# A change to a kernel

A Trainium2 kernel in raw Bass. Each change is traced through the code before it is run; then its result is given, and at the end why.

## The inputs

From the reference program:

~~~python
kernel_name = 'mk_adj_resnorm_d4_adj_r2_b6daa0'
~~~

The reference program's inputs, by name, type and shape:

~~~text
x: float32 [32, 256, 384]
adj: bool [32, 256, 256]
L0_gnn_W: float32 [12, 384, 32]
L0_gnn_b: float32 [32]
L0_gnn_w_src: float32 [12, 32, 1]
L0_gnn_w_dst: float32 [12, 32, 1]
L0_gnn_H_w: float32 [384, 384]
L0_gnn_H_b: float32 [384]
L1_gnn_Wq: float32 [384, 384]
L1_gnn_bq: float32 [384]
L1_gnn_Wk: float32 [384, 384]
L1_gnn_bk: float32 [384]
L1_gnn_Wv: float32 [384, 384]
L1_gnn_bv: float32 [384]
L1_gnn_Wf: float32 [384, 384]
L1_gnn_bf: float32 [384]
L2_gnn_Wq: float32 [384, 384]
L2_gnn_bq: float32 [384]
L2_gnn_Wk: float32 [384, 384]
L2_gnn_bk: float32 [384]
L2_gnn_Wv: float32 [384, 384]
L2_gnn_bv: float32 [384]
L2_gnn_Wf: float32 [384, 384]
L2_gnn_bf: float32 [384]
L3_gnn_Wq: float32 [384, 384]
L3_gnn_bq: float32 [384]
L3_gnn_Wk: float32 [384, 384]
L3_gnn_bk: float32 [384]
L3_gnn_Wv: float32 [384, 384]
L3_gnn_bv: float32 [384]
L3_gnn_Wf: float32 [384, 384]
L3_gnn_bf: float32 [384]
~~~

## The kernel

This version passes the check below. Parts that the changes do not touch are left out, as marked.

~~~python
import concourse.bass as bass
from concourse import mybir
from contextlib import ExitStack
F32 = mybir.dt.float32
F32R = mybir.dt.float32r
BF16 = mybir.dt.bfloat16
U8 = mybir.dt.uint8
ALU = mybir.AluOpType
ACT = mybir.ActivationFunctionType
P = 128
B, N, D = 32, 256, 384
NT = N // P
DC = D // P
HALVES = B // 2
EPS = 1e-5
GAT_HEADS, GAT_DIM = 12, 32
HEADS, HEAD_DIM = 6, 64
LAYERS = 3
# ... lines 19 to 22 left out
def at(per_unit, half, u, n):
    return half * (2 * per_unit) + (u * per_unit + n + START)
# ... lines 25 to 27 left out
def f32(ap):
    return ap.bitcast(F32)
def g_every_slot(eng, slot):
    slot((0, 0), (0, 1), None)
# ... lines 32 to 55 stand in the diff
def product(pe, out, a, b, first=True, last=True):
    pe.matmul(out, a[1], b[0], start=first, stop=False)
    pe.matmul(out, a[0], b[1], start=False, stop=False)
    return pe.matmul(out, a[0], b[0], start=False, stop=last)
def network(nc, x, adj, gat_w, gat_sd, gat_b, gat_hb, att_w, att_b_col, att_b_row, ident_dram, sel_dram, y, turned_dram):
# ... lines 61 to 68 left out
    Q, K, V, O = range(4)
    with ExitStack() as ctx:
        def sb(name, shape, dt=F32, within=ctx):
            return within.enter_context(nc.sbuf_tensor(name, shape, dt))
        def sem(name):
            return ctx.enter_context(nc.semaphore(name))
        x_sb = [sb(f"x{p}", [P, NT, D]) for p in range(2)]
        adj_sb = [sb(f"adj{p}", [P, NT, N], U8) for p in range(2)]
        g_mask = [sb(f"g_mask{p}", [P, NT, N], F32R) for p in range(2)]
        ident = sb("identity", [P, P])
        half_neg = sb("half_neg", [P, NT])
        xt_hi, xt_lo = sb("xt_hi", [P, DC, N], F32R), sb("xt_lo", [P, DC, N], F32R)
        residual = [sb(f"residual{p}", [P, NT, D]) for p in range(2)]
        mix = sb("mix", [P, NT, D])
# ... lines 83 to 86 left out
        out_sb = [sb(f"out{p}", [P, NT, D]) for p in range(2)]
        bc, br = sb("bc", [P, LAYERS, 3, DC]), sb("br", [P, LAYERS, D])
# ... lines 89 to 106 left out
            g_hb_stage, g_hb_hi = sb("g_hb_stage", [P, D], F32, loading), sb("g_hb_hi", [P, D], F32R, loading)
# ... lines 108 to 118 stand in the diff
        mask = [sb(f"mask{p}", [P, NT, N]) for p in range(2)]
# ... lines 120 to 122 left out
        v_sb = [sb("v0", [P, NT, D])]
# ... lines 124 to 131 left out
        v_sb.append(sb("v1", [P, NT, D]))
# ... lines 133 to 135 left out
        ct_hi, ct_lo = [sb("ct_hi0", [P, DC, N], F32R)], [sb("ct_lo0", [P, DC, N], F32R)]
# ... lines 137 to 152 left out
        s_ps = [ctx.enter_context(nc.psum_tensor(f"s{i}", [P, NT, N], F32)) for i in range(2)]
        pt_ps = [ctx.enter_context(nc.psum_tensor(f"pt{i}", [P, NT, N], F32)) for i in range(2)]
        cx_ps = ctx.enter_context(nc.psum_tensor("cx", [P, 512], F32))
        pj_ps = [ctx.enter_context(nc.psum_tensor(f"pj{i}", [P, 512], F32)) for i in range(3)]
# ... lines 157 to 164 left out
        g_mask_ready, g_x_share, g_x_used = sem("g_mask_ready"), sem("g_x_share"), sem("g_x_used")
# ... lines 166 to 169 left out
        g_back_made, g_back_read = sem("g_back_made"), sem("g_back_read")
# ... lines 171 to 181 left out
        stored = [sem(f"stored{p}") for p in range(2)]
# ... lines 183 to 189 stand in the diff
        v_read = sem("v_read")
        back_made, back_read = sem("back_made"), sem("back_read")
        scores, maxed, exped = sem("scores"), sem("maxed"), sem("exped")
# ... lines 193 to 214 left out
        def g_pj_bank(k):
            return pj_ps[g_BANK[k]]
        def g_back_bank(half, t):
# ... lines 218 to 230 stand in the diff
        def turns(half, u, c):
# ... lines 232 to 235 left out
            return 16 * (half * 2 + u + 1) + START
# ... lines 237 to 246 stand in the diff
            return half * 64 + (u - samples_back) * 32 + 32 + START
        def scored(half, u, c):
            return at(HEADS, half, u, 2 * c + 2 - HEADS)
        def rows_of(s):
            return slice(s * HEAD_DIM, (s + 1) * HEAD_DIM)
        def samples(half, u):
# ... lines 253 to 259 stand in the diff
            def g_load(half, u):
                s = half * 2 + u
                sp.dma_start(x_sb[u][:, :, :], x[bass.ds(s, 1), :, :].rearrange("o (t p) d -> p (o t) d", p=P)).then_inc(g_x_loaded[u], 16)
                sp.dma_start(adj_sb[u][:, :, :], adj[bass.ds(s, 1), :, :].rearrange("o (t p) d -> p (o t) d", p=P)).then_inc(g_x_loaded[u], 16)
            def g_store(half, u):
                held(sp, g_ln_done, at(NT, half, u, NT), passed)
                sp.dma_start(y[bass.ds(half * 2 + u, 1), :, :].rearrange("o (t p) d -> p (o t) d", p=P), out_sb[u][:, :, :]).then_inc(g_stored[u], 16)
# ... lines 267 to 276 stand in the diff
                load(pair, u)
            def load_weights(layer):
                if layer >= 2:
                    held(sp, back_made, at(NT, (layer - 1) * HALVES - 1, 1, NT), passed)
                sp.dma_start(w_whole[layer % 2][:, :, :, :], att_w[bass.ds(layer, 1), :, :].rearrange("o p n -> p (o n)").rearrange("p (m c n) -> p m c n", m=4, c=DC)).then_inc(w_loaded, 16)
            def move(half, u, c):
# ... lines 283 to 289 stand in the diff
                sp.wait_ge(fetched[c], fetches(half, u) - 16)
                sp.dma_start(turned_dram[c].rearrange("b (r k) n -> (b r) (k n)", k=BLOCKS),
                             turned_sb[b][:, :, :].rearrange("p k n -> p (k n)")).then_inc(laid[b], 16)
            def fetch(half, u, c):
# ... lines 294 to 333 stand in the diff
            for m in range(2):
                sp.dma_start(g_w_stage[:, m], gat_w[:, m]).then_inc(g_w_loaded[m], 16)
            for tile, source in ((g_sel, sel_dram), (g_sd_stage, gat_sd), (g_hb_stage, gat_hb)):
                sp.dma_start(tile[:], source).then_inc(g_consts_loaded, 16)
# ... lines 338 to 355 left out
            sp.wait_ge(g_stored[0], 16 + START)
            load(*first)
            g_store(HALVES - 2, 1)
# ... lines 359 to 376 stand in the diff
        @block.gpsimd
        def _(pool):
# ... lines 379 to 432 left out
            def make_mask(half, u, prev):
                if prev:
                    pool.wait_ge(maxed, at(HEADS, *prev, HEADS))
                held(pool, x_loaded[u], half * 32 + 32, passed)
                pool.tensor_scalar(mask[u][:, :, :], adj_sb[u][:, :, :], -1.0, -NEG * HEAD_DIM ** 0.5, ALU.add, ALU.mult).then_inc(mask_ready, 1)
            def add_output_bias(half, u, layer):
                pool.wait_ge(pj_made, split_of(half, u, X[1]))
                pool.wait_ge(back_read, at(NT, half, u, -NT))
                for t in range(NT):
                    last = pool.tensor_tensor(residual[u][:, t, :], x_sb[u][:, t, :], br[:, layer, :], ALU.add)
                last.then_inc(x_biased, 1)
            def inverse_std(half, u, eps):
                held(pool, aggr, at(NT, half, u, NT), passed)
                pool.tensor_scalar(var[:, :], mv[:, :, 1], eps, None, ALU.add).then_inc(var_eps, 1)
                pool.wait_ge(var_eps, at(1, half, u, 1))
                pool.tensor_tensor(rstd[:, :], var[:, :], half_neg[:, :], ALU.pow).then_inc(rstd_done, 1)
            def layer_norm(half, u):
                if half == 0:
                    pool.wait_ge(g_stored[u], 16 * HALVES + START)
                pool.wait_ge(stored[u], half * 16 + START)
                held(pool, rstd_done, at(1, half, u, 1), passed)
                for t in range(NT):
                    pool.tensor_scalar(out_sb[u][:, t, :], mix[:, t, :], mv[:, t, 0:1], rstd[:, t:t + 1], ALU.subtract, ALU.mult).then_inc(ln_done, 1)
            def normalise(half, u, c):
# ... lines 457 to 462 left out
            def split_weights(layer, part):
                pool.wait_ge(w_loaded, 16 * layer + 16)
                m, c = divmod(part, DC)
                hi, lo, whole = w_hi[layer % 2][:, m, c, :], w_lo[layer % 2][:, m, c, :], w_whole[layer % 2][:, m, c, :]
# ... lines 467 to 495 stand in the diff
                g_total(*g_even)
                make_mask(*second, None)
                pool.wait_ge(g_summed, at(1, *g_even, 1))
                pool.wait_ge(bias_loaded, LAYERS * 32)
                add_output_bias(*first, 0)
                g_inverse_std(*g_even, 4 * EPS)
                g_layer_norm(*g_even)
                normalise(*first, 0)
# ... lines 504 to 514 stand in the diff
            g_slot(None, (0, 0), None)
# ... lines 516 to 518 left out
            for pair in range(HALVES - 1):
                g_slot((pair, 1), (pair + 1, 0), (pair, 0))
                if 2 * pair < PARTS:
                    split_weights(0, 2 * pair)
                g_slot((pair + 1, 0), (pair + 1, 1), (pair, 1))
# ... lines 524 to 531 stand in the diff
            for m in range(2):
                act.wait_ge(g_w_loaded[m], 16)
                act.activation(g_w_hi[:, m], g_w_stage[:, m], ACT.Identity).then_inc(g_w_hi_done, 1)
# ... lines 535 to 636 left out
# ... lines 637 to 658 stand in the diff
                act.wait_ge(turned, turns(half, u, h // 2 - 2))
                for t in range(NT):
                    last = act.activation(probs[:, (HEADS * u + h) % 4, t, :], logits[:, h % 2, t, :], ACT.Exp, scale=-1.0,
                                          bias=nmax[:, u, h, t:t + 1], accum_out=sums[:, u, h, t:t + 1])
                last.then_inc(exped, 1)
            def high_ct(half, u, c, layer):
# ... lines 665 to 699 stand in the diff
                g_even_pt(*g_even, 5)
# ... lines 701 to 726 left out
# ... lines 727 to 732 stand in the diff
                g_elu_exp(*g_even)
# ... lines 734 to 747 left out
# ... lines 748 to 768 stand in the diff
            def g_lo_of_step(half, u, k):
                ps = g_pj_bank(k)
                if k in g_COPY_STEPS:
                    hi, lo, first = (xt_hi, xt_lo, g_X) if k < g_H else (g_tt_hi, g_tt_lo, g_TT)
                    cols = slice((k - first) * P, (k - first + 1) * P)
# ... lines 774 to 875 left out
# ... lines 876 to 891 stand in the diff
                    dve.wait_ge(mask_ready, at(1, half, u, 1))
                dve.wait_ge(scores, at(HEADS, half, u, h + 1))
# ... lines 894 to 899 left out
            def low_ct(half, u, c, layer):
                dve.wait_ge(ct_hi_done, at(DC, half, u, c + 1))
                dve.scalar_tensor_tensor(ct_lo[u][:, c, :], cx_banks[c], bc[:, layer, V, c:c + 1], f32(ct_hi[u][:, c, :]),
                                         ALU.add, ALU.subtract).then_inc(ct_split, 1)
            def invert(half, u, c):
                dve.wait_ge(exped, at(HEADS, half, u, 2 * c + 2))
                dve.reciprocal(recs[:, u, 2 * c:2 * c + 2, :], sums[:, u, 2 * c:2 * c + 2, :]).then_inc(inverted, 1)
            def turn(half, u, c):
# ... lines 908 to 915 left out
            def add_back(half, u, t):
                if (half, u, t) == (0, 0, 0):
                    dve.wait_ge(g_ln_done, at(NT, *g_odd, NT))
# ... lines 919 to 925 stand in the diff
                    dve.bn_stats(stats[:, t, :], mix[:, t, :]).then_inc(bn, 1)
# ... lines 927 to 974 stand in the diff
                g_odd_pt(*g_even, 5)
# ... lines 976 to 986 left out
# ... lines 987 to 993 stand in the diff
                g_odd_pt(*g_odd, 2)
                g_divide(*g_even, 1)
# ... lines 996 to 1021 left out
                mask_and_max(*first, 5)
                g_elu_and_gate(*g_odd)
# ... lines 1024 to 1030 stand in the diff
            dve.wait_ge(g_w_hi_done, 1)
            dve.tensor_tensor(g_w_lo[:, 0], g_w_stage[:, 0], f32(g_w_hi[:, 0]), ALU.subtract).then_inc(g_w_split, 1)
# ... lines 1033 to 1043 left out
            dve.tensor_tensor(g_hb[32:64, :], g_hb_stage[32:64, :], f32(g_hb_hi[32:64, :]), ALU.subtract).then_inc(g_w_split, 1)
            for k in (g_TT, g_TT + 1, g_SD):
# ... lines 1046 to 1053 stand in the diff
            def g_transpose_x(half, u, t):
# ... lines 1055 to 1141 left out
            def g_slot(cur, nxt, prev):
# ... lines 1143 to 1196 left out
                    g_make_gate(*nxt, 1, (0, 1, 2))
# ... lines 1198 to 1264 stand in the diff
                pe.wait_ge(v_read, at(NT, half, u, NT))
                for kt in range(NT):
                    for s in range(2):
                        h = 2 * c + s
                        run = slice((2 * kt + s) * NT * BLOCK, (2 * kt + s + 1) * NT * BLOCK)
# ... lines 1270 to 1314 stand in the diff
                make_qk(*first, 0, 0)
# ... lines 1316 to 1330 left out
                make_v(*first, 1, 0)
# ... lines 1332 to 1360 stand in the diff
    from concourse.bass_utils import run_bass_kernel_spmd
# ... lines 1362 to 1366 left out
    for h in range(GAT_HEADS):
        rows = slice(h * GAT_DIM, (h + 1) * GAT_DIM)
# ... lines 1369 to 1395 left out
~~~

## The check

Each version is built for the chip and then run in the instruction-level simulator with its race detector on. The run must end, and the outputs must be finite and agree with the reference within bounds. A version can fail by a data race, a semaphore race, a deadlock, NaN or inf, wrong values, a read of memory that it has not written, or a refusal by the build. The simulator fills memory that was never written with NaN and refuses most reads of bytes that still belong to an earlier tile. The race detector takes semaphore waits and drains, with what follows from them, as order. Queue order serves between TensorE's matmuls and transposes, except in the row-tile case below; on another engine it does not order a compute instruction's write after an earlier compute instruction's read, whatever the distance. It also counts as data races, when nothing orders them, two engines on one PSUM bank and 32-partition quadrant, reads included; two matmuls from different row tiles of one tiling mode into one bank and quadrant; and two Pool instructions in which different Q7 cores both read or both write the same 16 partitions, the cores being counted from each operand's start partition. A wait on an engine's compute instruction covers its earlier compute instructions. Most reads of SBUF or PSUM bytes last written under another tensor's name are refused, padding included.

## Change 1, to the kernel above

~~~diff
--- before.py
+++ after.py
@@ -32,24 +32,13 @@
     for pair in range(HALVES - 1):
         slot((pair, 1), (pair + 1, 0), (pair, 0))
         slot((pair + 1, 0), (pair + 1, 1), (pair, 1))
-def every_slot_of_all_layers(eng, slot):
-    for layer in range(LAYERS):
-        begin, here = layer * HALVES, (layer, layer, layer)
-        for pair in range(HALVES - 1):
-            half = begin + pair
-            slot((half, 1), (half + 1, 0), (half, 0), here, opening=half == 0, part=2 * pair - 6)
-            slot((half + 1, 0), (half + 1, 1), (half, 1), here, part=2 * pair - 5)
-        last, then = begin + HALVES - 1, begin + HALVES
-        if layer + 1 < LAYERS:
-            slot((last, 1), (then, 0), (last, 0), (layer, layer + 1, layer))
-            slot((then, 0), (then, 1), (last, 1), (layer + 1, layer + 1, layer))
-    slot((last, 1), None, (last, 0), here)
-    slot(None, None, (last, 1), here)
-def before(sample):
-    if sample is None or sample == (0, 0):
-        return None
-    half, u = sample
-    return (half, 0) if u else (half - 1, 1)
+def every_slot_of_all_layers(slot, behind=3):
+    def sample(i):
+        return divmod(i, 2) if 0 <= i < LAYERS * B else None
+    for i in range(2, LAYERS * B + behind):
+        slot(*(sample(i - k) for k in range(behind + 1)))
+def layer_of(half):
+    return half // HALVES
 def held(eng, sem, value, passed):
     eng.wait_ge(sem, value)
     eng.sem_inc(passed, 1)
@@ -108,11 +97,10 @@
         w_hi.append(sb("w_hi0", [P, 4, DC, D], F32R))
         with ExitStack() as projecting:
             g_w_hi, g_w_lo = sb("g_w_hi", [P, 2, DC, D], F32R, projecting), sb("g_w_lo", [P, 2, DC, D], F32R, projecting)
-        stack = sb("stack", [P, DC, 2, 2, N], F32R)
-        k_lo = sb("k_lo", [P, DC, 2, N], F32R)
+        stack = sb("stack", [P, DC, 2, 3, N], F32R)
         with ExitStack() as projecting:
             g_tt_hi, g_tt_lo = sb("g_tt_hi", [P, DC, N], F32R, projecting), sb("g_tt_lo", [P, DC, N], F32R, projecting)
-        split = [sb(f"split{i}", [P, 3, N], F32R) for i in range(2)]
+        split = [sb(f"split{i}", [P, 4, N], F32R) for i in range(2)]
         with ExitStack() as projecting:
             g_sd_hi, g_sd_lo = sb("g_sd_hi", [P, DC, P], F32R, projecting), sb("g_sd_lo", [P, DC, P], F32R, projecting)
             g_hb, g_ones = sb("g_hb", [P, D], F32R, projecting), sb("g_ones", [P, P], F32R, projecting)
@@ -183,7 +171,7 @@
         bias_loaded, w_loaded = sem("bias_loaded"), sem("w_loaded")
         w_hi_done, w_split = sem("w_hi_done"), sem("w_split")
         mask_ready, x_biased = sem("mask_ready"), sem("x_biased")
-        k_lo_zeroed, owned, moved = sem("k_lo_zeroed"), sem("owned"), [sem(f"moved{c}") for c in range(DC)]
+        zeroed, owned, moved = sem("zeroed"), sem("owned"), [sem(f"moved{c}") for c in range(DC)]
         pj_made, v_made = sem("pj_made"), sem("v_made")
         pj_hi = sem("pj_hi")
         pj_read = sem("pj_read")
@@ -218,13 +206,13 @@
             return pj_ps[2 if half == HALVES - 1 else g_BACK_BANK[t]]
         X, QK = (0, 1), (2, 3, 4)
         HI_STEPS = len(X) + len(QK)
-        FIRST_ORDER = ("x0", "x1", "none", "qk0", "v0", "qk1", "v1", "qk2")
-        BANK_ORDER = ("x0", "x1", "qk0", "qk1", "v0", "v1", "qk2", "back0", "back1")
+        CROSSING_BANKS = (dict(x0=0, x1=1, qk0=1, v0=0, qk1=1, v1=0, qk2=1), dict(x0=0, x1=1, qk0=0, qk1=1, qk2=0))
+        BANK_ORDER = ("v0", "x0", "v1", "x1", "back0", "back1", "qk0", "qk1", "qk2")
         def split_of(half, u, k):
             return at(HI_STEPS, half, u, (X + QK).index(k) + 1)
-        def bank(half, what):
-            if half == 0 and what in FIRST_ORDER:
-                return pj_ps[FIRST_ORDER.index(what) % 2]
+        def bank(half, u, what):
+            if half == 0 and what in CROSSING_BANKS[u]:
+                return pj_ps[CROSSING_BANKS[u][what]]
             return pj_ps[BANK_ORDER.index(what) % 3]
         def turn_buffer(u, c):
             return (DC * u + c) % 2
@@ -237,10 +225,10 @@
         def tokens(pt):
             return pt.rearrange("p b (t q) -> p t b q", t=NT)
         PARTS = 4 * DC
-        K_HI, Q_LO, Q_HI = range(3)
+        Q_LO, Q_HI, K_HI, K_LO = range(4)
         def weights_split(layer):
             return PARTS * (layer + 1)
-        STACK_K, STACK_Q = range(2)
+        STACK_Q, STACK_K, STACK_K_LO = range(3)
         def split_slot(u, c):
             return split[(u + c) % 2]
         def moves_of(half, u, samples_back=0):
@@ -253,7 +241,7 @@
             return y[bass.ds(half * 2 + u, 1), :, :].rearrange("o (t p) d -> p (o t) d", p=P)
         first, second = (0, 0), (0, 1)
         g_even, g_odd = (HALVES - 1, 0), (HALVES - 1, 1)
-        end_sample = (LAYERS * HALVES - 1, 1)
+        end = LAYERS * HALVES - 1
         block = ctx.enter_context(nc.Block())
         @block.sync
         def _(sp):
@@ -267,10 +255,13 @@
             def load(pair, u):
                 sp.dma_start(x_sb[u][:, :, :], samples(pair, u)).then_inc(x_loaded[u], 16)
                 sp.dma_start(adj_sb[u][:, :, :], adj[bass.ds(pair * 2 + u, 1), :, :].rearrange("o (t p) d -> p (o t) d", p=P)).then_inc(x_loaded[u], 16)
-            def store(half, pair, u):
+            def store(half, u):
                 held(sp, ln_done, at(NT, half, u, NT), passed)
-                sp.dma_start(samples(pair, u), out_sb[u][:, :, :]).then_inc(stored[u], 16)
-            def load_again(half, u, pair):
+                sp.dma_start(samples(half % HALVES, u), out_sb[u][:, :, :]).then_inc(stored[u], 16)
+            def load_again(half, u):
+                if half == LAYERS * HALVES - 1:
+                    return
+                pair = (half + 1) % HALVES
                 held(sp, x_biased, at(1, half, u, 1), passed)
                 if half < HALVES - 1:
                     sp.wait_ge(g_stored[u], 16 * (pair + 1) + START)
@@ -283,7 +274,7 @@
                 held(sp, pj_read, split_of(half, u, QK[c]), passed)
                 held(sp, scores, scored(half, u, c), passed)
                 for s in range(2):
-                    sp.dma_start(f32(stack[rows_of(1 - s), c, s, :, :]), f32(split_slot(u, c)[rows_of(s), K_HI:Q_LO + 1, :])).then_inc(moved[c], 16)
+                    sp.dma_start(f32(stack[rows_of(1 - s), c, s, STACK_Q:STACK_K + 1, :]), f32(split_slot(u, c)[rows_of(s), Q_LO:K_HI + 1:2, :])).then_inc(moved[c], 16)
             def lay(half, u, c):
                 b = turn_buffer(u, c)
                 held(sp, turned, turns(half, u, c), passed)
@@ -294,40 +285,38 @@
                 sp.wait_ge(laid[turn_buffer(u, c)], landings(half, u, c))
                 held(sp, contexts, at(DC, half, u, c + 1 - DC), passed)
                 sp.dma_start(pt_sb[:, c, :, :], turned_dram[c].rearrange("b p n -> p b n")).then_inc(fetched[c], 16)
-            def sample(half, u, stored_pair, loaded_pair):
-                cur = before((half, u))
-                move(half, u, 0)
+            def slot(new, cur, prev, old, stored):
+                if cur:
+                    move(*cur, 2)
+                if prev:
+                    fetch(*prev, 0)
+                    lay(*prev, 1)
+                    fetch(*prev, 1)
+                if stored:
+                    store(*stored)
+                elif prev == first:
+                    g_store(*g_odd)
+                if cur:
+                    load_again(*cur)
+                if prev:
+                    lay(*prev, 2)
+                    fetch(*prev, 2)
+                if new:
+                    move(*new, 0)
                 if cur:
                     lay(*cur, 0)
-                move(half, u, 1)
-                if cur:
-                    fetch(*cur, 0)
-                if stored_pair is not None:
-                    store(half - 2 + u, stored_pair, 1 - u)
-                if cur:
-                    lay(*cur, 1)
-                    fetch(*cur, 1)
-                    lay(*cur, 2)
-                move(half, u, 2)
-                if cur:
-                    fetch(*cur, 2)
-                if loaded_pair is not None:
-                    load_again(half, u, loaded_pair)
-            def samples_of_layer(layer):
-                begin, last = layer * HALVES, HALVES - 1
-                for pair in range(2):
-                    for u in range(2):
-                        behind = pair - 2 + u
-                        sample(begin + pair, u, behind % HALVES if layer or behind >= 0 else None, pair + 1)
-                        if layer == 0 and pair == 0:
-                            g_store(HALVES - 1, u)
-                if layer + 1 < LAYERS:
-                    load_weights(layer + 1)
-                for i in range(HALVES - 3):
-                    for u in range(2):
-                        sample(begin + 2 + i, u, i + u, i + 3)
-                for u in range(2):
-                    sample(begin + last, u, last - 2 + u, 0 if layer + 1 < LAYERS else None)
+                if new:
+                    move(*new, 1)
+                if new and new[1] and new[0] % HALVES == 2 and layer_of(new[0]) + 1 < LAYERS:
+                    load_weights(layer_of(new[0]) + 1)
+            def crossing():
+                for c in range(DC):
+                    move(*first, c)
+                load_again(*first)
+                g_store(*g_even)
+                move(*second, 0)
+                lay(*first, 0)
+                move(*second, 1)
             start(sp, *g_stored, *stored, *moved, *laid, *fetched)
             g_load(0, 0)
             sp.dma_start(ident[:, :], ident_dram).then_inc(g_ident_loaded, 16)
@@ -359,18 +348,8 @@
             held(sp, g_x_used, at(1, *g_odd, 1), passed)
             sp.wait_ge(g_stored[1], 16 + START)
             load(*second)
-            for layer in range(LAYERS):
-                samples_of_layer(layer)
-            end = LAYERS * HALVES - 1
-            lay(end, 1, 0)
-            fetch(end, 1, 0)
-            store(end - 1, HALVES - 2, 1)
-            lay(end, 1, 1)
-            fetch(end, 1, 1)
-            lay(end, 1, 2)
-            fetch(end, 1, 2)
-            store(end, HALVES - 1, 0)
-            store(end, HALVES - 1, 1)
+            crossing()
+            every_slot_of_all_layers(slot, behind=4)
             for u in range(2):
                 sp.wait_ge(g_stored[u], 16 * HALVES + START)
                 sp.wait_ge(stored[u], 16 * HALVES * LAYERS + START)
@@ -467,29 +446,27 @@
                 pool.tensor_copy(hi, whole).then_inc(w_hi_done, 1)
                 held(pool, w_hi_done, weights_split(layer - 1) + part + 1, passed)
                 pool.tensor_tensor(lo, whole, f32(hi), ALU.subtract).then_inc(w_split, 1)
-            def slot(cur, nxt, prev, layers, opening=False, part=None):
-                old = before(prev)
-                if cur:
+            def slot(new, cur, prev, old):
+                if prev:
+                    normalise(*prev, 2)
+                if cur:
+                    add_output_bias(*cur, layer_of(cur[0]))
                     normalise(*cur, 0)
                 if old:
                     inverse_std(*old, EPS)
                     layer_norm(*old)
                 if cur:
                     normalise(*cur, 1)
-                if nxt:
-                    make_mask(*nxt, prev)
-                if part is not None and 0 <= part < PARTS and layers[1] + 1 < LAYERS:
-                    split_weights(layers[1] + 1, part)
-                if cur:
-                    normalise(*cur, 2)
-                if nxt:
-                    add_output_bias(*nxt, layers[1])
-            def close(last):
-                inverse_std(*last, EPS)
-                layer_norm(*last)
+                if new:
+                    make_mask(*new, prev)
+                    part = 2 * (new[0] % HALVES) + new[1] - 8
+                    if 0 <= part < PARTS and layer_of(new[0]) + 1 < LAYERS:
+                        split_weights(layer_of(new[0]) + 1, part)
             def crossing():
                 g_share_of_x(*g_odd)
-                pool.memset(f32(k_lo[:, :, :, :]), 0.0).then_inc(k_lo_zeroed, 1)
+                for s in range(2):
+                    last = pool.memset(f32(stack[rows_of(1 - s), :, s, STACK_K_LO, :]), 0.0)
+                last.then_inc(zeroed, 1)
                 pool.wait_ge(g_gate_done, at(NT, *g_odd, NT))
                 make_mask(*first, None)
                 g_add_bias(*g_even)
@@ -504,11 +481,9 @@
                 g_add_bias(*g_odd)
                 normalise(*first, 1)
                 g_total(*g_odd)
-                normalise(*first, 2)
                 g_inverse_std(*g_odd, 4 * EPS)
                 g_layer_norm(*g_odd)
                 pool.wait_ge(g_summed, at(1, *g_odd, 1))
-                add_output_bias(*second, 0)
             pool.wait_ge(half_ready, 1)
             pool.wait_ge(g_consts_loaded, 4 * 16)
             pool.wait_ge(g_consts_ready, 1)
@@ -524,8 +499,7 @@
                 if 2 * pair + 1 < PARTS:
                     split_weights(0, 2 * pair + 1)
             crossing()
-            every_slot_of_all_layers(pool, slot)
-            close(end_sample)
+            every_slot_of_all_layers(slot)
         @block.scalar
         def _(act):
             start(act, pj_hi, owned, v_read, exped, ct_hi_done, g_pj_hi, g_lrelu, g_exped, g_pt_even_read, g_ctx_read, g_ctx_exp, g_gate_done)
@@ -637,22 +611,22 @@
             def copy_v(half, u, t):
                 act.wait_ge(v_made, at(NT, half, u, t + 1))
                 act.wait_ge(contexts, at(DC, half, u, -DC))
-                act.activation(v_sb[u][:, t, :], bank(half, f"v{t}")[:, 0:D], ACT.Identity).then_inc(v_read, 1)
+                act.activation(v_sb[u][:, t, :], bank(half, u, f"v{t}")[:, 0:D], ACT.Identity).then_inc(v_read, 1)
             def high_xt(half, u, t):
                 act.wait_ge(pj_made, split_of(half, u, X[t]))
-                act.activation(xt_hi[:, :, t * P:(t + 1) * P], bank(half, f"x{t}")[:, 0:D].rearrange("p (c n) -> p c n", c=DC), ACT.Identity).then_inc(pj_hi, 1)
+                act.activation(xt_hi[:, :, t * P:(t + 1) * P], bank(half, u, f"x{t}")[:, 0:D].rearrange("p (c n) -> p c n", c=DC), ACT.Identity).then_inc(pj_hi, 1)
             def high_qk(half, u, c, layer):
                 act.wait_ge(pj_made, split_of(half, u, QK[c]))
                 act.wait_ge(moved[(c + 1) % DC], moves_of(half, u, 0 if c == DC - 1 else 1))
                 act.wait_ge(owned, at(DC, half, u, c - 1))
                 for m, part in ((Q, Q_HI), (K, K_HI)):
-                    last = act.activation(split_slot(u, c)[:, part, :], bank(half, f"qk{c}")[:, m * N:(m + 1) * N], ACT.Identity, bias=bc[:, layer, m, c:c + 1])
+                    last = act.activation(split_slot(u, c)[:, part, :], bank(half, u, f"qk{c}")[:, m * N:(m + 1) * N], ACT.Identity, bias=bc[:, layer, m, c:c + 1])
                 last.then_inc(pj_hi, 1)
             def own_rows(half, u, c):
-                act.wait_ge(pj_hi, split_of(half, u, QK[c]))
+                act.wait_ge(pj_read, split_of(half, u, QK[c]))
                 act.wait_ge(scores, scored(half, u, c))
                 for s in range(2):
-                    last = act.activation(stack[rows_of(s), c, s, :, :], f32(split_slot(u, c)[rows_of(s), K_HI:Q_HI + 1:2, :]), ACT.Identity)
+                    last = act.activation(stack[rows_of(s), c, s, :, :], f32(split_slot(u, c)[rows_of(s), Q_HI:K_LO + 1, :]), ACT.Identity)
                 last.then_inc(owned, 1)
             def exp(half, u, h):
                 act.wait_ge(maxed, at(HEADS, half, u, h + 1))
@@ -665,35 +639,39 @@
                 act.wait_ge(contexts, at(DC, half, u, c + 1))
                 act.wait_ge(back_made, at(NT, half, u, -NT))
                 act.activation(ct_hi[u][:, c, :], cx_banks[c], ACT.Identity, bias=bc[:, layer, V, c:c + 1]).then_inc(ct_hi_done, 1)
-            def slot(cur, nxt, prev, layers, opening=False, part=None):
-                _, nxt_layer, prev_layer = layers
-                if nxt:
-                    high_xt(*nxt, 0)
-                    high_xt(*nxt, 1)
-                if cur:
+            def slot(new, cur, prev, old):
+                if old:
+                    high_ct(*old, 1, layer_of(old[0]))
+                    high_ct(*old, 2, layer_of(old[0]))
+                if cur:
+                    own_rows(*cur, 1)
+                if new:
+                    high_xt(*new, 0)
+                if cur:
+                    copy_v(*cur, 0)
                     exp(*cur, 0)
+                    copy_v(*cur, 1)
                     exp(*cur, 1)
-                if nxt:
-                    high_qk(*nxt, 0, nxt_layer)
-                    own_rows(*nxt, 0)
-                if cur:
+                if new:
+                    high_xt(*new, 1)
+                if cur:
+                    own_rows(*cur, 2)
                     exp(*cur, 2)
+                if new:
+                    high_qk(*new, 0, layer_of(new[0]))
+                if cur:
                     exp(*cur, 3)
-                if nxt:
-                    high_qk(*nxt, 1, nxt_layer)
-                    own_rows(*nxt, 1)
-                if prev:
-                    high_ct(*prev, 0, prev_layer)
-                    high_ct(*prev, 1, prev_layer)
-                    high_ct(*prev, 2, prev_layer)
+                if new:
+                    own_rows(*new, 0)
+                    high_qk(*new, 1, layer_of(new[0]))
                 if cur:
                     exp(*cur, 4)
+                if new:
+                    high_qk(*new, 2, layer_of(new[0]))
+                if prev:
+                    high_ct(*prev, 0, layer_of(prev[0]))
+                if cur:
                     exp(*cur, 5)
-                if nxt:
-                    copy_v(*nxt, 0)
-                    copy_v(*nxt, 1)
-                    high_qk(*nxt, 2, nxt_layer)
-                    own_rows(*nxt, 2)
             def crossing():
                 g_relu(*g_odd, 0)
                 g_relu(*g_odd, 1)
@@ -727,6 +705,7 @@
                 g_relu(*g_odd, 10)
                 high_qk(*first, 1, 0)
                 g_copy_ct(*g_odd, 0)
+                act.wait_ge(zeroed, 1)
                 own_rows(*first, 0)
                 g_relu(*g_odd, 11)
                 g_exp(*g_odd, 9)
@@ -748,21 +727,17 @@
                 high_qk(*second, 0, 0)
                 own_rows(*first, 2)
                 exp(*first, 2)
-                copy_v(*second, 0)
                 high_qk(*second, 1, 0)
                 exp(*first, 3)
                 own_rows(*second, 0)
-                copy_v(*second, 1)
                 g_elu_exp(*g_odd)
-                own_rows(*second, 1)
                 exp(*first, 4)
+                high_qk(*second, 2, 0)
                 exp(*first, 5)
-                high_qk(*second, 2, 0)
-                own_rows(*second, 2)
             g_slot(None, (0, 0), None)
             g_every_slot(act, g_slot)
             crossing()
-            every_slot_of_all_layers(act, slot)
+            every_slot_of_all_layers(slot)
         @block.vector
         def _(dve):
             start(dve, pj_read, back_read, maxed, inverted, turned, ct_split, bn, aggr, g_pj_read, g_hi_copied, g_back_read, g_maxed, g_inverted, g_pt_odd_read, g_ctx_min, g_elu_done, g_gated, g_bn, g_aggr)
@@ -876,16 +851,12 @@
             def low_xt(half, u, t):
                 dve.wait_ge(pj_hi, split_of(half, u, X[t]))
                 cols = slice(t * P, (t + 1) * P)
-                dve.tensor_tensor(xt_lo[:, :, cols], bank(half, f"x{t}")[:, 0:D].rearrange("p (c n) -> p c n", c=DC), f32(xt_hi[:, :, cols]), ALU.subtract).then_inc(pj_read, 1)
+                dve.tensor_tensor(xt_lo[:, :, cols], bank(half, u, f"x{t}")[:, 0:D].rearrange("p (c n) -> p c n", c=DC), f32(xt_hi[:, :, cols]), ALU.subtract).then_inc(pj_read, 1)
             def low_qk(half, u, c, layer):
                 dve.wait_ge(pj_hi, split_of(half, u, QK[c]))
-                dve.wait_ge(scores, scored(half, u, c))
-                parts, ps = split_slot(u, c), bank(half, f"qk{c}")
-                dve.scalar_tensor_tensor(parts[:, Q_LO, :], ps[:, Q * N:(Q + 1) * N], bc[:, layer, Q, c:c + 1], f32(parts[:, Q_HI, :]), ALU.add, ALU.subtract)
-                for s in range(2):
-                    rows = rows_of(s)
-                    last = dve.scalar_tensor_tensor(k_lo[rows, c, s, :], ps[rows, K * N:(K + 1) * N], bc[rows, layer, K, c:c + 1],
-                                                    f32(parts[rows, K_HI, :]), ALU.add, ALU.subtract)
+                parts, ps = split_slot(u, c), bank(half, u, f"qk{c}")
+                for m, hi, lo in ((Q, Q_HI, Q_LO), (K, K_HI, K_LO)):
+                    last = dve.scalar_tensor_tensor(parts[:, lo, :], ps[:, m * N:(m + 1) * N], bc[:, layer, m, c:c + 1], f32(parts[:, hi, :]), ALU.add, ALU.subtract)
                 last.then_inc(pj_read, 1)
             def mask_and_max(half, u, h):
                 if h == 0:
@@ -919,7 +890,7 @@
                 dve.wait_ge(x_biased, at(1, half, u, 1))
                 dve.wait_ge(ln_done, at(NT, half, u, 0))
                 dve.wait_ge(back_made, at(NT, half, u, t + 1))
-                dve.tensor_tensor(mix[:, t, :], bank(half, f"back{t}")[:, 0:D], residual[u][:, t, :], ALU.add).then_inc(back_read, 1)
+                dve.tensor_tensor(mix[:, t, :], bank(half, u, f"back{t}")[:, 0:D], residual[u][:, t, :], ALU.add).then_inc(back_read, 1)
             def statistics(half, u):
                 for t in range(NT):
                     dve.wait_ge(back_read, at(NT, half, u, t + 1))
@@ -927,48 +898,48 @@
                 for t in range(NT):
                     held(dve, bn, at(NT, half, u, t + 1), passed)
                     dve.bn_aggr(mv[:, t, :], stats[:, t, :]).then_inc(aggr, 1)
-            def slot(cur, nxt, prev, layers, opening=False, part=None):
-                _, nxt_layer, prev_layer = layers
-                old = before(prev)
+            def slot(new, cur, prev, old):
+                if old:
+                    low_ct(*old, 1, layer_of(old[0]))
+                if cur:
+                    mask_and_max(*cur, 0)
+                if old:
+                    low_ct(*old, 2, layer_of(old[0]))
+                if new:
+                    low_xt(*new, 0)
+                if cur:
+                    mask_and_max(*cur, 1)
+                if prev:
+                    turn(*prev, 2)
+                if new:
+                    low_xt(*new, 1)
+                if cur:
+                    mask_and_max(*cur, 2)
+                    invert(*cur, 0)
+                if old:
+                    add_back(*old, 0)
+                if cur:
+                    mask_and_max(*cur, 3)
                 if old:
                     add_back(*old, 1)
-                if nxt:
-                    low_xt(*nxt, 0)
-                    low_xt(*nxt, 1)
-                if cur:
-                    mask_and_max(*cur, 0)
-                    mask_and_max(*cur, 1)
-                if old:
                     statistics(*old)
-                if cur:
-                    invert(*cur, 0)
-                    mask_and_max(*cur, 2)
-                    mask_and_max(*cur, 3)
-                if nxt:
-                    low_qk(*nxt, 0, nxt_layer)
-                if cur:
+                if new:
+                    low_qk(*new, 0, layer_of(new[0]))
+                if cur:
+                    invert(*cur, 1)
+                    mask_and_max(*cur, 4)
                     turn(*cur, 0)
-                    invert(*cur, 1)
-                if nxt:
-                    low_qk(*nxt, 1, nxt_layer)
-                if cur:
-                    mask_and_max(*cur, 4)
+                if new:
+                    low_qk(*new, 1, layer_of(new[0]))
+                if cur:
                     mask_and_max(*cur, 5)
-                if prev:
-                    low_ct(*prev, 0, prev_layer)
-                    low_ct(*prev, 1, prev_layer)
-                    low_ct(*prev, 2, prev_layer)
-                if cur:
                     turn(*cur, 1)
+                if new:
+                    low_qk(*new, 2, layer_of(new[0]))
+                if prev:
+                    low_ct(*prev, 0, layer_of(prev[0]))
+                if cur:
                     invert(*cur, 2)
-                    turn(*cur, 2)
-                if nxt:
-                    low_qk(*nxt, 2, nxt_layer)
-                if prev:
-                    add_back(*prev, 0)
-            def close(last):
-                add_back(*last, 1)
-                statistics(*last)
             def crossing():
                 g_maximum(*g_odd, 0)
                 g_maximum(*g_odd, 1)
@@ -987,7 +958,6 @@
                 g_maximum(*g_odd, 7)
                 g_divide(*g_even, 0)
                 dve.wait_ge(bias_loaded, LAYERS * 32)
-                dve.wait_ge(k_lo_zeroed, 1)
                 low_qk(*first, 0, 0)
                 g_maximum(*g_odd, 8)
                 g_maximum(*g_odd, 9)
@@ -1024,7 +994,6 @@
                 turn(*first, 1)
                 invert(*first, 2)
                 low_qk(*second, 2, 0)
-                turn(*first, 2)
                 g_statistics(*g_odd)
             g_lo_of_step(0, 0, g_X)
             g_lo_of_step(0, 0, g_X + 1)
@@ -1046,8 +1015,7 @@
                 g_lo_of_step(0, 0, k)
             g_every_slot(dve, g_slot)
             crossing()
-            every_slot_of_all_layers(dve, slot)
-            close(end_sample)
+            every_slot_of_all_layers(slot)
         @block.tensor
         def _(pe):
             start(pe, pj_made, v_made, back_made, scores, contexts, g_pj_made, g_back_made, g_scores, g_transposed, g_contexts)
@@ -1198,67 +1166,77 @@
                 if cur:
                     g_four_contexts(*cur, 1)
                     g_pair_of_transposes(*cur, 4)
-            def transpose_x(half, u, t, opening):
-                if opening:
-                    pe.wait_ge(v_read, at(NT, half, u, 0))
-                if half or opening:
-                    pe.wait_ge(pj_read, at(HI_STEPS, half, u, 0))
-                if t == 1:
-                    pe.wait_ge(back_read, at(NT, half, u, 1 - 3 * NT))
+            def transpose_x(half, u, t):
+                if (half, u) == second:
+                    pe.wait_ge(v_read, at(NT, *first, NT))
+                    pe.wait_ge(pj_read, split_of(*first, QK[2]))
+                elif t == 0:
+                    pe.wait_ge(pj_read, split_of(half, u, QK[1]) - HI_STEPS)
+                elif half:
+                    pe.wait_ge(v_read, at(NT, half, u, 1 - NT))
                 if t == 0:
                     pe.wait_ge(x_loaded[u], half * 32 + 32)
                 for c in range(DC):
-                    last = pe.transpose(bank(half, f"x{t}")[:, c * P:(c + 1) * P], x_sb[u][:, t, c * P:(c + 1) * P], ident[:, :])
+                    last = pe.transpose(bank(half, u, f"x{t}")[:, c * P:(c + 1) * P], x_sb[u][:, t, c * P:(c + 1) * P], ident[:, :])
                 last.then_inc(pj_made, 1)
             def make_qk(half, u, chunk, layer):
                 if chunk == 0:
                     pe.wait_ge(w_split, weights_split(layer))
                     pe.wait_ge(pj_read, split_of(half, u, X[1]))
-                    pe.wait_ge(back_read, at(NT, half, u, 2 - 3 * NT))
-                elif half == 0 or chunk == 2:
+                elif (half, u) == first:
                     pe.wait_ge(pj_read, split_of(half, u, QK[chunk - 1]))
+                elif (half, u) == second:
+                    pe.wait_ge(pj_read, split_of(half, u, (X[1], QK[0])[chunk - 1]))
+                else:
+                    pe.wait_ge(back_read, at(NT, half, u, chunk - 3 * NT))
+                    if chunk == 2:
+                        pe.wait_ge(v_read, at(NT, half, u, 0))
                 hi, lo = w_hi[layer % 2], w_lo[layer % 2]
                 cols = slice(chunk * P, (chunk + 1) * P)
                 for m in (Q, K):
                     for c in range(DC):
-                        last = product(pe, bank(half, f"qk{chunk}")[:, m * N:(m + 1) * N], (hi[:, m, c, cols], lo[:, m, c, cols]), (xt_hi[:, c, :], xt_lo[:, c, :]),
+                        last = product(pe, bank(half, u, f"qk{chunk}")[:, m * N:(m + 1) * N], (hi[:, m, c, cols], lo[:, m, c, cols]), (xt_hi[:, c, :], xt_lo[:, c, :]),
                                        first=c == 0, last=c == DC - 1)
                 last.then_inc(pj_made, 1)
             def make_v(half, u, t, layer):
-                if t == 1 and half == 0:
-                    pe.wait_ge(v_read, at(NT, half, u, 1))
-                elif t == 1:
-                    pe.wait_ge(pj_read, split_of(half, u, QK[0]))
+                if (half, u) == first:
+                    pe.wait_ge(v_read, at(NT, half, u, t))
+                elif (half, u) == second:
+                    pe.wait_ge(pj_read, split_of(half, u, QK[2]))
+                    pe.wait_ge(g_back_read, at(NT, *g_odd, NT))
+                else:
+                    pe.wait_ge(pj_read, split_of(half, u, QK[2 * t]))
                 hi, lo = w_hi[layer % 2], w_lo[layer % 2]
                 rows = slice(t * P, (t + 1) * P)
                 for c in range(DC):
-                    last = product(pe, bank(half, f"v{t}")[:, 0:D], (xt_hi[:, c, rows], xt_lo[:, c, rows]), (hi[:, V, c, :], lo[:, V, c, :]),
+                    last = product(pe, bank(half, u, f"v{t}")[:, 0:D], (xt_hi[:, c, rows], xt_lo[:, c, rows]), (hi[:, V, c, :], lo[:, V, c, :]),
                                    first=c == 0, last=c == DC - 1)
                 last.then_inc(v_made, 1)
-            def make_back(half, u, t, nxt, layer):
+            def make_back(half, u, t, new, cur, layer):
                 if t == 0:
                     pe.wait_ge(ct_split, at(DC, half, u, DC))
-                if nxt:
-                    pe.wait_ge(v_read, at(NT, *nxt, t + 1))
-                else:
-                    pe.wait_ge(back_read, at(NT, half, u, t + 1 - NT))
+                    pe.wait_ge(pj_read, split_of(*new, X[0]) if new else split_of(end, 1, QK[2]))
+                elif cur:
+                    pe.wait_ge(v_read, at(NT, *cur, NT))
+                pe.wait_ge(back_read, at(NT, half, u, t + 1 - NT))
                 hi, lo = w_hi[layer % 2], w_lo[layer % 2]
                 rows = slice(t * P, (t + 1) * P)
                 for c in range(DC):
-                    last = product(pe, bank(half, f"back{t}")[:, 0:D], (ct_hi[u][:, c, rows], ct_lo[u][:, c, rows]), (hi[:, O, c, :], lo[:, O, c, :]),
+                    last = product(pe, bank(half, u, f"back{t}")[:, 0:D], (ct_hi[u][:, c, rows], ct_lo[u][:, c, rows]), (hi[:, O, c, :], lo[:, O, c, :]),
                                    first=c == 0, last=c == DC - 1)
                 last.then_inc(back_made, 1)
-            def pair_of_scores(half, u, c):
-                pe.wait_ge(maxed, at(HEADS, half, u, 2 * c))
-                pe.wait_ge(pj_read, split_of(half, u, QK[c]))
-                pe.wait_ge(owned, at(DC, half, u, c + 1))
-                pe.wait_ge(moved[c], moves_of(half, u))
-                for s in range(2):
-                    for t in range(NT):
-                        queries = stack[:, c, s, STACK_Q, t * P:(t + 1) * P]
-                        pe.matmul(s_ps[s][:, t, :], queries, k_lo[:, c, s, :], start=True, stop=False)
-                        last = pe.matmul(s_ps[s][:, t, :], queries, stack[:, c, s, STACK_K, :], start=False, stop=True)
-                    last.then_inc(scores, 1)
+            def scores_of(half, u, h):
+                c, s = divmod(h, 2)
+                pe.wait_ge(maxed, at(HEADS, half, u, h - 1))
+                if s == 0:
+                    pe.wait_ge(pj_read, split_of(half, u, QK[c]))
+                    pe.wait_ge(owned, at(DC, half, u, c + 1))
+                    pe.wait_ge(moved[c], moves_of(half, u))
+                for t in range(NT):
+                    queries = stack[:, c, s, STACK_Q, t * P:(t + 1) * P]
+                    pe.matmul(s_ps[s][:, t, :], queries, stack[:, c, s, STACK_K_LO, :], start=True, stop=False)
+                    last = pe.matmul(s_ps[s][:, t, :], queries, stack[:, c, s, STACK_K, :], start=False, stop=True)
+                last.then_inc(scores, 1)
             def pair_of_contexts(half, u, c):
                 pe.wait_ge(ct_split, at(DC, half, u, c + 1 - DC))
                 pe.wait_ge(fetched[c], fetches(half, u))
@@ -1270,45 +1248,48 @@
                         last = pe.matmul(cx_banks[c][rows_of(s), :], v_sb[u][:, kt, h * HEAD_DIM:(h + 1) * HEAD_DIM], tokens(pt_sb[:, c, :, run]),
                                          start=kt == 0, stop=kt == NT - 1)
                 last.then_inc(contexts, 1)
-            def slot(cur, nxt, prev, layers, opening=False, part=None):
-                _, nxt_layer, prev_layer = layers
-                if opening:
-                    pe.wait_ge(g_back_read, at(NT, *g_odd, NT))
-                if nxt:
-                    transpose_x(*nxt, 0, opening)
-                    transpose_x(*nxt, 1, opening)
-                if cur:
-                    pair_of_scores(*cur, 0)
-                if nxt:
-                    make_qk(*nxt, 0, nxt_layer)
-                if cur:
-                    pair_of_scores(*cur, 1)
-                if nxt:
-                    make_qk(*nxt, 1, nxt_layer)
-                if prev:
-                    pair_of_contexts(*prev, 0)
-                    pair_of_contexts(*prev, 1)
-                    pair_of_contexts(*prev, 2)
-                if cur:
-                    pair_of_scores(*cur, 2)
-                if nxt:
-                    make_v(*nxt, 0, nxt_layer)
-                    make_v(*nxt, 1, nxt_layer)
-                    make_qk(*nxt, 2, nxt_layer)
-                if prev:
-                    make_back(*prev, 0, nxt, prev_layer)
-                    make_back(*prev, 1, nxt, prev_layer)
+            def slot(new, cur, prev, old):
+                if cur:
+                    scores_of(*cur, 0)
+                    make_v(*cur, 0, layer_of(cur[0]))
+                if new:
+                    transpose_x(*new, 0)
+                if cur:
+                    scores_of(*cur, 1)
+                    make_v(*cur, 1, layer_of(cur[0]))
+                    scores_of(*cur, 2)
+                if new:
+                    transpose_x(*new, 1)
+                if old:
+                    make_back(*old, 0, new, cur, layer_of(old[0]))
+                if cur:
+                    scores_of(*cur, 3)
+                if old:
+                    make_back(*old, 1, new, cur, layer_of(old[0]))
+                if new:
+                    make_qk(*new, 0, layer_of(new[0]))
+                if cur:
+                    scores_of(*cur, 4)
+                if new:
+                    make_qk(*new, 1, layer_of(new[0]))
+                if cur:
+                    scores_of(*cur, 5)
+                if new:
+                    make_qk(*new, 2, layer_of(new[0]))
+                if prev:
+                    for c in range(DC):
+                        pair_of_contexts(*prev, c)
             def crossing():
                 g_scores_of(*g_odd, 0)
                 g_scores_of(*g_odd, 1)
                 g_pair_of_transposes(*g_even, 5)
                 g_scores_of(*g_odd, 2)
                 pe.wait_ge(g_pj_read, g_reads(*g_odd, g_SD))
-                transpose_x(*first, 0, True)
+                transpose_x(*first, 0)
                 g_scores_of(*g_odd, 3)
                 g_four_contexts(*g_even, 2)
                 pe.wait_ge(g_gate_done, at(NT, *g_odd, 1))
-                transpose_x(*first, 1, True)
+                transpose_x(*first, 1)
                 g_scores_of(*g_odd, 4)
                 g_scores_of(*g_odd, 5)
                 g_pair_of_transposes(*g_odd, 0)
@@ -1332,29 +1313,30 @@
                 make_qk(*first, 2, 0)
                 g_pair_of_transposes(*g_odd, 4)
                 g_four_contexts(*g_odd, 1)
-                transpose_x(*second, 0, True)
-                transpose_x(*second, 1, True)
+                transpose_x(*second, 0)
+                transpose_x(*second, 1)
                 g_pair_of_transposes(*g_odd, 5)
                 pe.wait_ge(g_maxed, at(GAT_HEADS, *g_odd, GAT_HEADS))
-                pair_of_scores(*first, 0)
+                scores_of(*first, 0)
+                scores_of(*first, 1)
                 g_four_contexts(*g_odd, 2)
                 make_qk(*second, 0, 0)
-                pair_of_scores(*first, 1)
-                make_v(*second, 0, 0)
+                scores_of(*first, 2)
+                scores_of(*first, 3)
                 g_make_back(*g_odd, 0, g_odd if g_odd == g_even else None, None)
                 make_qk(*second, 1, 0)
                 pe.wait_ge(g_back_read, at(NT, *g_odd, 1))
                 g_make_back(*g_odd, 1, g_odd if g_odd == g_even else None, None)
                 pe.wait_ge(g_pt_even_read, g_evictions(*g_odd, GAT_HEADS - 2))
                 pe.wait_ge(g_pt_odd_read, g_evictions(*g_odd, GAT_HEADS - 1))
-                pair_of_scores(*first, 2)
-                make_v(*second, 1, 0)
+                scores_of(*first, 4)
+                scores_of(*first, 5)
                 make_qk(*second, 2, 0)
             pe.wait_ge(g_ident_loaded, 16)
             g_slot(None, (0, 0), None)
             g_every_slot(pe, g_slot)
             crossing()
-            every_slot_of_all_layers(pe, slot)
+            every_slot_of_all_layers(slot)
 def kernel(**inputs):
     import numpy as np
     import concourse.bacc as bacc
~~~

### Trace

1. Hunks in order.
- `every_slot_of_all_layers`: slot i gets samples i, i-1, i-2, i-3 (i-4 on SP), starting at i=2.
- `k_lo` is folded into `stack` (three parts); `split` grows to four parts; `zeroed` replaces `k_lo_zeroed`.
- Banks, steady order mod 3: bank 0 holds v0, x1, qk0; bank 1 x0, back0, qk1; bank 2 v1, back1, qk2. Half 0: `first` keeps its table, `second` has x0=0, x1=1, qk0=0, qk1=1, qk2=0.
- SP: `move` takes `Q_LO:K_HI + 1:2`; new `slot` and `crossing`; `g_store(*g_odd)` moves.
- Pool: memset of the `STACK_K_LO` rows; new slot order.
- ACT: `own_rows` waits on `pj_read` and copies three parts; `zeroed` wait.
- DVE: `low_qk` writes K_LO into `split` and loses its `scores` wait.
- PE: new waits in `transpose_x`, `make_qk`, `make_v`, `make_back`; `scores_of` per head.

2. Values. Own rows hold (Q_HI, K_HI, K_LO); moved rows hold (Q_LO, K_HI, 0). Q·K_LO gives Q_HI·K_LO, and Q·K gives (Q_HI+Q_LO)·K_HI: the same three terms. `Q_LO:K_HI + 1:2` is parts 0 and 2. Space: stack +6 KiB, `k_lo` −6 KiB, split +2 KiB; the total cannot be formed from the printed lines.

3. Zero rows. The memsets write partitions 64–127 (s=0) and 0–63 (s=1), different bytes. A wait on the last covers the first. Is PE ordered after them? `act.wait_ge(zeroed, 1)` precedes `own_rows(*first, 0)`, and `scores_of` waits `owned`. `move` never touches part 2.

4. Split slots. Sample j chunk c reuses the slot of the chunk before the previous one. `high_qk` waits `moved[(c + 1) % DC]` and `owned` at `c - 1`: chunk 0 needs own_rows(j-1,1), chunk 1 needs own_rows(j-1,2), chunk 2 needs own_rows(j,0). ACT issues each of them earlier in the slot. `low_qk` follows through `pj_hi`, so the dropped `scores` wait is not needed: DVE no longer writes what PE reads.

5. Stack overwrite. `scored(c)` is head 2c+1 of the previous sample. `own_rows(*new, 0)` needs `scores_of(*cur, 1)`, early in the PE slot. `move(*new, 1)` needs `scores_of(*cur, 3)`. Both are issued without depending on those copies.

6. Steady banks, slot i (new=i, cur=i-1, old=i-3).
- Bank 0: v0(cur) waits `pj_read` of cur's QK[0]. x1(new) waits `v_read` at `1 - NT`, which is copy_v(cur,0). qk0(new) waits X[1] low.
- Bank 1: x0(new) waits `split_of(QK[1]) - HI_STEPS`, cur's qk1 low. back0(old) waits new's X[0]. qk1(new) waits `back_read` at 1−6: 2i−5 = 2(i−3)+1, add_back(old,0).
- Bank 2: v1 waits QK[2] of cur. back1 waits `v_read` at cur NT. qk2 waits 2i−4, add_back(old,1), and `v_read` at 2i.
Each reuse has its wait.

7. Is `xt` overwritten under `make_v(cur)`? `make_v(cur,0)` reads columns 0:128 and precedes `transpose_x(new,0)`; `high_xt` waits that transpose's `pj_made`. `make_v(cur,1)` reads 128:256 and precedes `transpose_x(new,1)`. MATMULs complete in program order, as the Trainium skill, TensorE: Matmul & The Clock Gate, states. `make_qk(cur,2)` lies in the previous slot.

8. First slots. i=2: new=(1,0), cur=second, prev=first. `make_v(second,0)` uses bank 0 after second's qk2 low (bank 0) and `g_back_read` of g_odd; v1 in bank 2 follows the g_odd backs under the same wait. x0(new), bank 1: value 10−1... `split_of(1,0,QK[1])` = 10+4, minus 5 = 9, second's qk1 low, bank 1. x1 has half=1 and waits `v_read` 3. qk1 and qk2 wait `back_read` at −1 and 0 plus START, met if START ≥ 1; START is left out. At i=3, back0(first) waits new's X[0], back1 waits `v_read` 6.

9. PE crossing. `transpose_x(*second)` waits first's `v_read` NT and QK[2] low, freeing banks 0 and 1. `make_qk(second,1)` (bank 1) waits X[1]; `make_qk(second,2)` (bank 0) waits QK[0]. `transpose_x(first,0)` waits `pj_read` at 4−5 = −1+START. `make_v(first,0)` uses bank 0, last held by x0, covered by the X[1] wait of qk0. `transpose_x(first,1)` has no new wait; different bank.

10. Deadlock, slot to slot. PE `scores_of(cur,2)` needs `owned` chunk 1 (ACT slot head, after high_ct(old,1..2), whose contexts come from the previous PE slot) and `moved[1]` (previous SP slot). ACT `copy_v(cur,0)` waits contexts of old: done. `make_back(old,0)` needs low_ct(old,2), early on DVE. `scores_of(cur,4)` needs `move(*cur, 2)`, first on SP, needing low_qk(cur,2) of the previous slot. `high_qk(new,1)` needs that same move. `high_qk(new,0)` needs move(cur,1). `high_qk(new,2)` needs `move(*new, 0)`, which stands behind `lay(*prev, 2)` (DVE `turn(*prev, 2)`), `load_again(*cur)` (Pool `add_output_bias`) and `store`. `exp(cur,0)` waits `turned` of prev chunk 1; `exp(cur,2)` waits prev chunk 2, issued on DVE before `mask_and_max(cur,2)`. `normalise(*prev, 2)` needs invert(prev,2) from the previous slot. No cycle appears.

11. `add_output_bias(cur)` waits `back_read` at −NT: both add_backs of sample i−3+... at(u,−2) = 2(i−1)−2 = 2(i−2), which counts samples 0..i−3. Sample i−3 is `old`, the last user of `residual[u]`; its add_backs run mid-slot i on DVE. On Pool this wait precedes `normalise(*cur, 0)`. Does add_back(old,1) depend on Pool's later work? It needs `x_biased` of old, `ln_done` of i−4 (previous slot) and `make_back`, behind `scores_of(cur,3)`. `turn(*prev, 2)` needs `normalise(*prev, 2)`, ahead of the wait. `turn(*cur, 0)` comes after add_back. `transpose_x(new,0)` needs new's load from the previous SP slot. Not circular.

12. `make_mask(new, prev)` in slot i; `mask_and_max(new,0)` in slot i+1. `load_again(cur)` overwrites `adj_sb[u]` after `x_biased`; `make_mask` read it a slot earlier on Pool, and the wait on the later instruction covers it. `load_again` across layers reads `y` of sample i−1−30, stored long before; the lines ordering it are unprinted or unchanged.

13. Crossing on SP. `g_store(*g_odd)` moves to slot 2; `layer_norm(second)` waits `g_stored[1]` in slot 4, `layer_norm(first)` waits `g_store(*g_even)`. Pool's crossing `normalise(first,0)` and `lay(*first, 0)` precede `move(*second, 1)`, needed by `scores_of(second,2)` only in slot 2; `high_qk(second,2)` needs move(second,0), issued.

14. Weights. `load_weights(2)` at sample 37 waits `back_made` of sample 31, made in slot 34. `split_weights(2)` starts at sample 40, after that load. Parts 0..11 finish at index 19, before the next layer.

15. Tail. Slots 96–98 (99 on SP). back0 without `new` waits the final qk2 low. back1(old=94) in slot 97 has no cur; `back_read` at 2−2 = 0 covers sample 93's add_backs, issued after v1(95) was read in slot 96. Slot 96 back0(93) follows qk1(95) low by the QK[2] wait. Stores reach 48 per parity.

16. Weighing. No fault is found in the printed lines. The riskiest accesses are bank 1's back0→qk1 reuse, closed by `pe.wait_ge(back_read, at(NT, half, u, chunk - 3 * NT))`, and the residual wait of step 11. The 2 KiB growth and the unprinted crossing lines stay unverified. The forecast is a pass.

Verdict before the run: it passes the check (chance of passing: 66 in 100).

### Result

The version failed with a data race.

~~~text
RaceCondition: Serialization hazard (Pool instruction with Q7 core 4 writing SBUF partitions 64-79 then Pool instruction with Q7 core 0 writing SBUF partitions 64-79): the earlier instruction is Pool instruction #528 and engine Pool is only synchronized with Pool instructions through #527 when the current instruction issues; two Q7 cores both reading, or both writing, the same 16 SBUF partitions at the same time can corrupt data and hang the Pool engine (seen on trn2 hardware). Make the Pool engine wait for the earlier instruction's completion before it issues the current one.
Earlier instruction:
I-6238 :  PL TensorTensor wait:S[g_x_share]>=40 out=[dt.float32@residual1_set:[[768, 128], [1, 768]]] in=[dt.float32@residual1_set:[[768, 128], [1, 768]], dt.float32@x1_set:[[768, 128], [1, 768]]] op=AluOpType.mult  update:S[g_x_used]++1
Current instruction:
I-6239 :  PL Memset out=[dt.float32@stack_set+295424:[[4608, 64], [1536, 3], [1, 256]]] mode=Const constant=0 
~~~

## Trying a fix

The message names two adjacent Pool instructions. Earlier #528 is the TensorTensor of `g_share_of_x(*g_odd)` over 128 partitions, so its core 4 writes 64-79. The Memset covers `rows_of(1 - s)` for s=0, partitions 64-127. Cores are counted from its start partition, so core 0 writes 64-79, with no wait between. The change narrowed the whole-tensor memset of `k_lo` to halves. The same slip follows: `make_mask(*first, None)` covers 128 partitions, and no printed wait on `zeroed` separates it from that memset. A repair can restore one core assignment, or add waits or explicit drains on both sides. Starting both memsets at partition 0 serves both sides with one line. Clearing the live K_LO rows is harmless, because ACT waits `zeroed` before `own_rows(*first, 0)` writes them.

~~~diff
--- before.py
+++ after.py
@@ -466,5 +466,5 @@
                 g_share_of_x(*g_odd)
                 for s in range(2):
-                    last = pool.memset(f32(stack[rows_of(1 - s), :, s, STACK_K_LO, :]), 0.0)
+                    last = pool.memset(f32(stack[:, :, s, STACK_K_LO, :]), 0.0)
                 last.then_inc(zeroed, 1)
                 pool.wait_ge(g_gate_done, at(NT, *g_odd, NT))
~~~

Both memsets and their full-height neighbours then give each 16-partition group to one core. The two memsets write different bytes, and the wait on `zeroed` covers both before any live row is written. Counts and space are unchanged. The remaining risk is a fault hidden until now: `stack` likely lies on the former `g_w_hi` and `g_w_lo` bytes, whose last reads must precede the memset, and the new slot order has not yet run to its end. Chance of passing: 74 in 100.

The patched version passed the check.

The run confirms that starting both memsets at partition 0 cures the fault without an added wait; it was not run on a chip. The patch gives up nothing of the change except that the live K_LO rows are zeroed first. That `make_mask(*first, None)` would have raced too was not tested alone. The cause ties the TensorTensor to `g_share_of_x(*g_odd)`, whose body is left out, so that tie is likely only.

## Why change 1 failed

The deciding rule comes from the check's description: Q7 cores are counted from each operand's start partition, and two Pool instructions may not, when nothing orders them, have different cores writing the same 16 partitions, whatever the tensors. The removed `k_lo` memset covered all partitions from partition 0, so it gave each 16-partition group to the same core as a Pool instruction over all 128 partitions does. The message says that this can corrupt data and hang the Pool engine, as seen on trn2. The Trainium skill, GPSIMD Engine Reference, agrees that consecutive Pool instructions are no barrier.

The trace in hindsight. Step 3 missed the fault at "The memsets write partitions 64–127 (s=0) and 0–63 (s=1), different bytes." That sentence is true, but the step compared the two memsets only with each other and only by bytes, then checked the readers. It never looked at the Pool neighbours: the printed crossing shows `g_share_of_x(*g_odd)` directly ahead and `make_mask(*first, None)` behind.

Step 16 inherited the miss by naming bank 1's reuse and the residual wait as the riskiest accesses. Both are sound by the recounts of steps 6 and 11, and the patched version passed with them untouched.

To carry over. When a change adds a Pool instruction or changes the start partition of one of its operands, count the Q7 cores from each operand's start and compare them with the Pool instructions before and after it that no wait or drain orders against it. If different cores both write or both read the same 16 partitions, even of different tensors, either a wait or an explicit drain must order the later instruction after the earlier one's completion, or the operands must be placed so that the same core serves those partitions in both.
